# A change to a kernel

A Trainium2 kernel in raw Bass. Each change is traced through the code before it is run; then its result is given, and at the end why.

## The inputs

From the reference program:

~~~python
kernel_name = 'mk_xattn_ffn_d4_seqx_r8_530e8c'
~~~

The reference program's inputs, by name, type and shape:

~~~text
x: float32 [4, 256, 256]
itok_BxS_13_99985: int32 [4, 256]
ctx_2048: float32 [4, 256, 256]
L0_ffn_w1: float32 [682, 256]
L0_ffn_w3: float32 [682, 256]
L0_ffn_w2: float32 [256, 682]
L1_xattn_w: float32 [256]
L1_xattn_u: float32 [256]
L1_ffn_gate_weight: float32 [64, 256]
L1_ffn_inv_mapping: int32 [8, 8]
L1_ffn_mask_up_W: float32 [8, 256, 8]
L1_ffn_gate_W: float32 [8, 176, 256]
L1_ffn_gate_qa: float32 [8, 8, 8, 256]
L1_ffn_gate_qb: float32 [8, 8, 176, 8]
L1_ffn_gate_scale: float32 [8, 176]
L1_ffn_up_W: float32 [8, 176, 256]
L1_ffn_up_qa: float32 [8, 8, 8, 256]
L1_ffn_up_qb: float32 [8, 8, 176, 8]
L1_ffn_up_scale: float32 [8, 176]
L1_ffn_down_W: float32 [8, 256, 176]
L1_ffn_down_qa: float32 [8, 8, 8, 176]
L1_ffn_down_qb: float32 [8, 8, 256, 8]
L1_ffn_down_scale: float32 [8, 256]
L1_ffn_sh_gate_W: float32 [352, 256]
L1_ffn_sh_up_W: float32 [352, 256]
L1_ffn_sh_down_W: float32 [256, 352]
L2_xattn_Wq: float32 [256, 256]
L2_xattn_bq: float32 [256]
L2_xattn_Wkv: float32 [256, 512]
L2_xattn_bkv: float32 [512]
L2_xattn_Wp: float32 [256, 256]
L2_xattn_bp: float32 [256]
L2_ffn_w1: float32 [704, 256]
L2_ffn_w2: float32 [704, 256]
L2_ffn_w3: float32 [256, 704]
L3_xattn_Wq: float32 [256, 256]
L3_xattn_Wg: float32 [256, 256]
L3_xattn_bg: float32 [256]
L3_xattn_Wkv: float32 [512, 256]
L3_xattn_Wo: float32 [256, 256]
L3_ffn_gate_w: float32 [1024, 256]
L3_ffn_up_w: float32 [1024, 256]
L3_ffn_down_w: float32 [256, 1024]
~~~

## The kernel

This version passes the check below. Parts that the changes do not touch are left out, as marked.

~~~python
from contextlib import ExitStack
import math
import concourse.bass as bass
from concourse import mybir
ALU = mybir.AluOpType
ACT = mybir.ActivationFunctionType
AX = mybir.AxisListType
F32 = mybir.dt.float32
BF16 = mybir.dt.bfloat16
I32 = mybir.dt.int32
I16 = mybir.dt.int16
F16 = mybir.dt.float16
F32R = mybir.dt.float32r
P = 128
D = 256
KC = D // P
BATCH = 4
SEQ = 256
TOK = BATCH * SEQ
TT = TOK // P
HALF = 512
TH = TOK // HALF
# ... lines 23 to 44 left out
def build(nc, a, out, stop=None):
# ... lines 46 to 49 left out
    with ExitStack() as ctx:
        def sb(name, shape, dt=F32):
            return ctx.enter_context(nc.sbuf_tensor(name, shape, dt))
        def sem(name):
            return ctx.enter_context(nc.semaphore(name))
        ps = ctx.enter_context(nc.psum_tensor("ps", [P, 8, 512], F32))
        x_t = sb("x_t", [P, KC, TOK])
        xn_t = sb("xn_t", [P, KC, TOK])
        xc = sb("xc", [P, TH, KC, HALF])
        sq = sb("sq", [P, KC, HALF])
        sd = sb("sd", [P, TH, 4])
        rsd = sb("rsd", [P, TH, 4])
        rsd_diag = sb("rsd_diag", [P, 4, P])
        ctx_t = sb("ctx_t", [P, KC, TOK])
# ... lines 64 to 71 left out
        with nc.sbuf_tensor("arena", [P, ARENA * 256], F32) as arena:
# ... lines 73 to 81 left out
        class Cut:
            def __init__(self, kb):
                self.at = int(kb * 256)
            def __call__(self, shape, dt=F32, parts=P):
# ... lines 86 to 96 left out
                assert self.at <= ARENA * 256, self.at / 256
# ... lines 98 to 115 left out
        assert c.at / 256 <= 75
# ... lines 117 to 119 left out
        assert c.at / 256 <= 34
# ... lines 121 to 147 left out
        assert c.at / 256 <= late_at
        c = Cut(45.0625)
        slots = []
        for _ in range(2):
            slots.append(dict(
# ... lines 153 to 157 left out
        def part_weights(b):
            b.update(mainT=c([2, 2 * KC * P], F32R), restT=c([2, KC * PACK], F32R), qaT=c([2, KC * P], F32R))
        part_weights(slots[1])
# ... lines 161 to 170 stand in the diff
                  mr=c([TT, NE + 2]), wd=c([TT, NE]), wdT=c([TOK]), fl=c([TT, NE]), fm=c([TT, NE]),
                  gmx=c([TT * NF]), gt=c([TT, GATES]))
        moe = dict(xe=xc[:, 0], s=xc[:, 1], h=sq[:, 0, :], pack=sq[:, 1, :], wr=act_buf[:, :, :], sr=hid_buf[:, :, :],
                   aw=c([HALF]), xe_parts=c([TH, 2, KC, HALF], F32R))
        part_weights(slots[0])
        assert c.at / 256 <= 45.25
# ... lines 177 to 187 left out
        att_small = dict(amax=c([TT * HEADS]), inv=c([TT * HEADS]), sq=c([TT, HEADS]), sk=c([TT * HEADS]),
                         z=c([TT, HEADS]), rz=c([HEADS]), nm=c([3]), bias=c([3]), sv=c([KC]), vinv=c([KC]),
# ... lines 190 to 196 left out
        assert c.at / 256 <= late_at
# ... lines 198 to 200 left out
        assert c2.at / 256 <= k_end
# ... lines 202 to 209 left out
        assert c3.at / 256 <= late_at
# ... lines 211 to 214 left out
        bd = c([BATCH, KC, P])
        dd = c([BATCH, KC, P])
        bg = c([KC])
        lx_qmin = c([2, KC, SEQ])
        lx_q = c([2, KC, SEQ])
        lx_gate = c([2, KC, SEQ])
        lx_den = c([KC, SEQ])
        lx_o = c([2, KC, SEQ])
        wt_l3 = [c([KC, H3]), c([KC, H3]), c([8, D])]
        assert c.at / 256 <= late_at
# ... lines 225 to 234 left out
        dve_step, act_step, pool_step = sem("dve_step"), sem("act_step"), sem("pool_step")
        const_ready = sem("const_ready")
        load = {n: sem("load_" + n) for n in ("ctx", "x", "tid", "l0", "l1", "mu", "wku", "inv", "moe0", "moe1",
                                               "l2w", "l2x", "l2", "l3x", "bg", "l3")}
        turned, evac_act, evac_dve = sem("turned"), sem("evac_act"), sem("evac_dve")
        weights_fixed = sem("weights_fixed")
        x_ready = sem("x_ready")
        ln_mean, ln_xc, ln_sq, ln_var, ln_sd, ln_diag, ln_rows, xn_ready = (sem(n) for n in (
            "ln_mean", "ln_xc", "ln_sq", "ln_var", "ln_sd", "ln_diag", "ln_rows", "xn_ready"))
        hid_ready, act_ready, gated, hid_used, y_ready = (sem(n) for n in (
            "hid_ready", "act_ready", "gated", "hid_used", "y_ready"))
        xn_high, xn_low, hid_high, hid_low = (sem(n) for n in ("xn_high", "xn_low", "hid_high", "hid_low"))
# ... lines 247 to 253 stand in the diff
            "moe_masked", "moe_fixed", "moe_turn_a", "moe_turn_d", "moe_ev_act", "moe_ev_dve", "slots_clear"))
        moe_xh, moe_xl, moe_high = sem("moe_xh"), sem("moe_xl"), sem("moe_high")
        (moe_mu, moe_wrm, moe_srm, moe_xe, moe_wr, moe_sr, moe_a, moe_aw, moe_h, moe_s, moe_sm, moe_hg, moe_ad,
         moe_awd, moe_y, moe_x) = (sem(n) for n in (
             "moe_mu", "moe_wrm", "moe_srm", "moe_xe", "moe_wr", "moe_sr", "moe_a", "moe_aw", "moe_h", "moe_s",
             "moe_sm", "moe_hg", "moe_ad", "moe_awd", "moe_y", "moe_x"))
        pj_ready, pj_used, v_ready, qk_split, head_turned, head_copied = (sem(n) for n in (
            "pj_ready", "pj_used", "v_ready", "qk_split", "head_turned", "head_copied"))
        vn_ready, vn_turned, v_copied = sem("vn_ready"), sem("vn_turned"), sem("v_copied")
        att_s, att_max, att_bias, att_exp, att_v, att_o_used = (
            sem(n) for n in ("att_s", "att_max", "att_bias", "att_exp", "att_v", "att_o_used"))
        att_t = [sem(f"att_t{i}") for i in range(4)]
        att_rz = sem("att_rz")
        ot_turned, ot_copied, att_done = sem("ot_turned"), sem("ot_copied"), sem("att_done")
        lx_kv, lx_min_r, lx_exp_r, lx_kf, lx_v, lx_sum, lx_bd = (sem(n) for n in (
            "lx_kv", "lx_min_r", "lx_exp_r", "lx_kf", "lx_v", "lx_sum", "lx_bd"))
        lx_qg, lx_qmin_r, lx_act, lx_qf, lx_att, lx_or, lx_x = (sem(n) for n in (
            "lx_qg", "lx_qmin_r", "lx_act", "lx_qf", "lx_att", "lx_or", "lx_x"))
        xt_turned, xt_copied, xq_ready, xq_turned, xq_copied = (sem(n) for n in (
            "xt_turned", "xt_copied", "xq_ready", "xq_turned", "xq_copied"))
        res_copied = sem("res_copied")
        m_gu, m_act, m_mul, m_h, m_ht, m_htc, m_o, m_res = (sem(n) for n in (
            "m_gu", "m_act", "m_mul", "m_h", "m_ht", "m_htc", "m_o", "m_res"))
        stored = [sem("stored_even"), sem("stored_odd")]
        groups = []
        def turn_in(rows, nat, dst, wait, fixed):
# ... lines 280 to 286 left out
            for r0, ws in todo:
                turns = [(P, w, k * 256 + j * P, nat[0:w, r0 // P + j, k * P:(k + 1) * P])
                         for k in range(KC) for j, w in enumerate(ws)]
# ... lines 290 to 307 left out
        def tokens_turned(nat, dst, wait):
            for h in range(TH):
# ... lines 310 to 313 left out
        mark("x", lambda: tokens_turned(x_nat, x_t, (load["x"], 16)))
        mark("ctx", lambda: tokens_turned(ctx_nat, ctx_t, (load["ctx"], 16)))
# ... lines 316 to 320 left out
        mark("l1", lambda: three(w_l1, wt_l1, H1, (load["l1"], 16 * 5), 0))
# ... lines 322 to 335 left out
        by_dve = [g % 2 == 1 and not marks["l1"][0] <= g < marks["small"][1] and g < marks["l3"][0] for g in range(len(groups))]
# ... lines 337 to 360 left out
        def copy_out(eng, name, dve, part=None):
            for g in part_of(name, part):
                if by_dve[g] != dve:
                    continue
                eng.wait_ge(turned, g + 1)
                for dst, m, col, step, n in groups[g][1]:
                    k = dst.shape[1]
                    src = ps[0:m, 6 + g % 2, col:col + k * step].rearrange("p (k n) -> p k n", k=k)[:, :, 0:n]
                    if dve:
                        last = eng.tensor_copy(dst, src)
                    else:
                        last = eng.activation(dst, src, ACT.Copy)
                last.then_inc(evac_dve if dve else evac_act, 1)
        def std_ffn(name, wts, h):
            ch = chunks(h)
            return dict(name=name, n=len(ch), rows=[w for _, w in ch],
# ... lines 377 to 379 left out
        l0x = dict(name="l0x", n=4 * KC, rows=[P] * 4 * KC,
                   w1=lambda k, i: ctx_t[:, k, i * P:(i + 1) * P], w3=None,
                   w2=lambda i, o: ctx_t[:, i % KC, (i // KC) * SEQ + o * P:(i // KC) * SEQ + (o + 1) * P])
        l0 = std_ffn("l0", wt_l0, H0)
        l1 = std_ffn("l1", wt_l1, H1)
        l2 = std_ffn("l2", wt_l2, H2)
        unit = split_unit = 0
        for s in (l0x, l0, l1, l2):
            s["u0"], s["v0"] = unit, split_unit
            unit += TH * s["n"]
            s["split"] = s["name"] in SPLIT
            if s["split"]:
                split_unit += TH * s["n"]
        LN = dict(l0x=0, l0=1, wkv=2, l1=3, l2x=4, l2=5, l3x=6, l3=7)
        def ln_bank(name, h):
            return 4 if (name, h) in (("l0x", 0), ("l1", 0), ("l1", 1), ("l2", 0)) else 6
        INSIDE = dict(l0x=(("l0x", 1), ("l0", 0)), l0=(("l0", 1), ("wkv", 0)), l1=(None, ("l2x", 0)),
                      l2=(("l2", 1), ("l3x", 0)))
        def ln_steps(n):
            if n < 6:
                return dict(mean=0, xc=0, sq=1, var=1, sd=2, diag=2, rows=2, xn=2, parts=2)
# ... lines 401 to 406 stand in the diff
            return slice(h * HALF, (h + 1) * HALF)
        UNITS = TT * HEADS
        VALUES_LAG = 4
# ... lines 410 to 416 left out
        def _(sp):
# ... lines 418 to 428 left out
            for w, n in zip(w_l1, ("L1_ffn_sh_gate_W", "L1_ffn_sh_up_W", "L1_ffn_sh_down_W")):
                rows_in(w, a[n], load["l1"])
# ... lines 431 to 440 left out
            def load_slot(f, s):
# ... lines 442 to 446 left out
                for j, (w, qb, qa, sc) in enumerate((
# ... lines 448 to 469 left out
            sp.wait_ge(x_ready, 2 * LN["wkv"] + 2)
            for n, d in (("L1_xattn_w", wk["w"]), ("L1_xattn_u", wk["u"])):
                sp.dma_start(d, a[n].rearrange("(k p) -> p k", p=P),
                             allow_slow_non_contiguous=True).then_inc(load["wku"], 16)
# ... lines 474 to 487 left out
            sp.wait_ge(x_ready, 2 * LN["l2x"] + 2)
# ... lines 489 to 499 left out
            sp.wait_ge(x_ready, 2 * LN["l2"] + 2)
# ... lines 501 to 511 left out
        def _(pool):
            made = 0
            def step(ins):
                nonlocal made
                made += 1
                ins.then_inc(pool_step, 1)
                pool.wait_ge(pool_step, made)
# ... lines 519 to 524 left out
            pool.sem_inc(const_ready, 1)
# ... lines 526 to 546 left out
                step(pool.affine_select(out=rp, in_=rp, compare_op=ALU.not_equal, fill=1.0, base=-NK * m,
                                        pattern=[[0, 2], [-1, NK], [0, NR]], channel_multiplier=1))
            step(pool.iota(e_col[0:NE, :], pattern=[[0, 1]], base=0, channel_multiplier=1,
# ... lines 550 to 573 stand in the diff
                return pe.matmul(o, l, r, start=start, stop=stop)
# ... lines 575 to 581 stand in the diff
                    last = mm(ps[:, ln_bank(name, h), :], mean_w[:, :], x_t[:, k, tok(h)], k == 0, k == KC - 1)
                last.then_inc(ln_mean, 1)
            def ln_var_of(name, h):
# ... lines 585 to 597 left out
            def ffn(s, between=None):
                L = LN[s["name"]]
# ... lines 600 to 602 left out
                for h in range(TH):
# ... lines 604 to 606 left out
                    else:
                        pe.wait_ge(xn_ready, 2 * L + h + 1)
                        xs = [xn_t[:, :, :]]
                    norm = INSIDE[name][h]
                    def down(i):
# ... lines 612 to 619 left out
                        if i == 0:
                            pe.wait_ge(x_ready, 2 * L + h + 2)
# ... lines 622 to 627 left out
                    for i in range(s["n"]):
# ... lines 629 to 633 left out
                        for j, w in enumerate([s["w1"], s["w3"]] if s["w3"] else [s["w1"]]):
                            for k in range(KC):
                                for x in xs:
                                    last = mm(ps[0:r, b + j, :], w(k, i), x[:, k, tok(h)], k == 0 and x is xs[0],
# ... lines 638 to 672 left out
            ln_mean_of("wkv", 1)
            ln_var_of("wkv", 1)
            ln_rows_of("wkv", 1)
            pe.wait_ge(xn_ready, 2 * LN["wkv"] + 2)
            pe_turn(pe, "l1")
# ... lines 678 to 682 left out
            def turn_first(f, s):
                b = slots[s]
                pe.wait_ge(moe_fixed, f + 1)
                for k in range(KC):
                    turned(P, 1, k * P, b["qa"][:, k * P:(k + 1) * P])
                turned(PACK, 1, 320, b["dqa"][0:64, 0:PACK])
                turned(P, 1, 256, b["dqa"][0:64, PACK:]).then_inc(moe_turn_a, 1)
                for j in range(2):
                    for k in range(KC):
                        last = turned(P, 3, (2 * j + k) * P, b["main"][:, j, k * P:(k + 1) * P])
                last.then_inc(moe_turn_d, 1)
            def turn_second(f, s):
# ... lines 695 to 700 left out
                    turned(P, 3, k * P, b["d"][:, k, PACK:])
                for k in range(KC):
                    last = turned(PACK, 3, 256 + k * P, b["d"][:, k, 0:PACK])
# ... lines 704 to 713 stand in the diff
                    last = mm(ps[:, 0, t * NE:(t + 1) * NE], xn_t[:, k, t * P:(t + 1) * P], gw_t[:, k, :],
                              k == 0, k == KC - 1)
            last.then_inc(rt_logits, 1)
# ... lines 717 to 734 left out
            def correction(f, s, h):
                n = f * 2 + h
                g = [masked[0:GATES, s, j, tok(h)] for j in range(2)]
# ... lines 738 to 801 left out
            def unit(f, s, h, final):
# ... lines 803 to 807 left out
                if not final:
                    pe.wait_ge(moe_xe, f * 2 + (h + 2))
                    (turn_first, turn_second)[h](f + 1, 1 - s)
# ... lines 811 to 816 left out
            with pe.Fori(0, NF // 2 - 1) as pair:
                for s in range(2):
                    for h in range(TH):
                        unit(pair * 2 + s, s, h, False)
            for f in (NF - 2, NF - 1):
                for h in range(TH):
                    unit(f, f % 2, h, f == NF - 1)
            pe.wait_ge(moe_x, 2 * NF + 1)
            ffn(l1, sums(2, 0))
            ln_mean_of("l2x", 1)
            pe.wait_ge(load["l2w"], 16 * 4)
            for n in range(2 * TT):
                t = n % TT
                src, w, row = (xn_t, wq2, bq_row) if n >= TT else (ctx_t, wkv2, bk_row)
# ... lines 831 to 908 left out
            pe.wait_ge(x_ready, 2 * LN["l2"] + 2)
# ... lines 910 to 982 left out
            for h in range(TH):
                ln_mean_of("l3", h)
            for h in range(TH):
# ... lines 986 to 988 left out
                tokens_turned_back(xn_t, h)
            for h in range(TH):
                tokens_turned_back(x_t, h, lambda n: (xt_copied, n + 1))
# ... lines 992 to 1000 left out
            def gate_up(t):
# ... lines 1002 to 1004 left out
                for i in range(4):
                    j, c2_ = divmod(i, 2)
# ... lines 1007 to 1040 left out
        def _(act):
            def ln_sq_of(name, h):
                n = 2 * LN[name] + h
                act.wait_ge(ln_xc, n + 1)
                if n:
                    act.wait_ge(ln_var, n)
                act.activation(sq[:, :, :], xc[:, h], ACT.Square).then_inc(ln_sq, 1)
            def ln_sd_of(name, h):
                n = 2 * LN[name] + h
                act.wait_ge(ln_var, n + 1)
                act.activation(sd[:, h, :], ps[:, ln_bank(name, h) + 1, 0:4], ACT.Sqrt, bias=eps_col[:, :]
                               ).then_inc(ln_sd, 1)
            def ln_high(name, h):
                if name in SPLIT:
                    act.wait_ge(xn_ready, 2 * LN[name] + h + 1)
                    act.activation(xn_parts[name][0][:, :, tok(h)], xn_t[:, :, tok(h)], ACT.Copy).then_inc(xn_high, 1)
# ... lines 1057 to 1063 left out
            def ffn(s, func, scale=None):
                at = ln_steps(s["n"])
                for h in range(TH):
                    norm = INSIDE[s["name"]][h]
                    for i in range(s["n"]):
# ... lines 1069 to 1073 left out
                        act.activation(act_buf[0:r, u % 2, :], ps[0:r, 2 * (u % 2), :], func,
                                       scale=1.0 if scale is None else scale[0:r, :]).then_inc(act_ready, 1)
                        if s["split"] and i:
                            hidden_high(s, h, i - 1)
                        if norm and i == at["sq"]:
                            ln_sq_of(*norm)
                        if norm and i == at["sd"]:
                            ln_sd_of(*norm)
# ... lines 1082 to 1086 left out
            copy_out(act, "x", False)
            ln_sq_of("l0x", 0)
            copy_out(act, "ctx", False)
            ln_sd_of("l0x", 0)
# ... lines 1091 to 1111 stand in the diff
                act.activation(b["qaT"][:, 0, :], ps[:, 1, 0:256], ACT.Copy)
                act.activation(b["dqa_restT"][0:PACK], ps[0:PACK, 1, 320:384], ACT.Copy)
                act.activation(b["dqaT"], ps[:, 1, 256:320], ACT.Copy).then_inc(moe_ev_act, 1)
            def copy_second(f, s):
                b = slots[s]
                act.wait_ge(moe_turn_a, f * 2 + 2)
                act.activation(b["restT"][:, 0, :], ps[:, 1, 0:KC * PACK], ACT.Copy)
                act.activation(b["qbT"], ps[:, 1, 256:384], ACT.Copy)
# ... lines 1120 to 1131 stand in the diff
                           ACT.Copy).then_inc(rt_gates_sb, 1)
            def spread(f, s, h):
                n = f * 2 + h
# ... lines 1135 to 1155 left out
            with act.Fori(0, NF // 2 - 1) as pair:
                for s in range(2):
                    for h in range(TH):
                        unit(pair * 2 + s, s, h, False)
            for f in (NF - 2, NF - 1):
                for h in range(TH):
                    unit(f, f % 2, h, f == NF - 1)
            ffn(l1, ACT.Silu)
            ln_sq_of("l2x", 1)
            for n in range(2 * TT):
                t = n % TT
                if n == 2:
                    ln_sd_of("l2x", 1)
# ... lines 1169 to 1171 left out
                else:
                    act.activation(q_tok[:, t, :], ps[:, n % 4, 0:D], ACT.Copy, scale=1.0 / math.sqrt(HD)
# ... lines 1174 to 1182 left out
            def exponentials(u):
                t, i = divmod(u, HEADS)
# ... lines 1185 to 1187 left out
                act.activation(att_y[:, u % 4, :].rearrange("p (a b) -> p a b", a=2), ps[:, score_banks(u), :], ACT.Exp,
                               bias=att_small["bias"][:, u % 3:u % 3 + 1], scale=att_small["sq"][:, t, i:i + 1],
# ... lines 1190 to 1192 left out
            ln_sq_of("l2", 0)
            copy_out(act, "l2", False, (0, 2))
            ln_sd_of("l2", 0)
            ln_high("l2", 0)
            copy_out(act, "l2", False, (1, 2))
            ffn(l2, ACT.Sigmoid)
            copy_out(act, "lx", False)
            ln_sq_of("l3x", 1)
            for t in range(TT):
                if t == TT // 2:
                    ln_sd_of("l3x", 1)
# ... lines 1204 to 1209 left out
                act.activation(lx_exp[:, t % 2, :], lx_min[:, t % 2, :], ACT.Exp).then_inc(lx_exp_r, 1)
            act.wait_ge(load["bg"], 16)
            for b in range(BATCH):
                act.wait_ge(lx_qmin_r, b + 1)
                act.activation(lx_qmin[:, b % 2], lx_qmin[:, b % 2], ACT.Exp).then_inc(lx_act, 1)
# ... lines 1215 to 1217 left out
                for o in range(KC):
                    last = act.activation(lx_gate[:, b % 2, o, :], ps[:, 1, o * SEQ:(o + 1) * SEQ], ACT.Sigmoid,
                                          bias=bg[:, o:o + 1])
                last.then_inc(lx_act, 1)
                copy_out(act, "l3", False, (b, BATCH))
            for h in range(TH):
                ln_sq_of("l3", h)
                ln_sd_of("l3", h)
            for n in range(4, 8):
                h, k = divmod(n - 4, 2)
# ... lines 1228 to 1230 left out
            for n in range(4):
                h, k = divmod(n, 2)
                act.wait_ge(xq_turned, n + 1)
                act.activation(xq_t[:, k, tok(h)], ps[:, 4 + k, :], ACT.Copy).then_inc(xq_copied, 1)
# ... lines 1235 to 1251 left out
        def _(dve):
            made = 0
            def step(ins):
                nonlocal made
                made += 1
                ins.then_inc(dve_step, 1)
                dve.wait_ge(dve_step, made)
            TS, TTN, STT = dve.tensor_scalar, dve.tensor_tensor, dve.scalar_tensor_tensor
            def b3(v, n):
                return v.unsqueeze(2).to_broadcast([P, v.shape[1], n])
            def ln_xc_of(name, h):
                dve.wait_ge(ln_mean, 2 * LN[name] + h + 1)
                b = ln_bank(name, h)
                TTN(xc[:, h], x_t[:, :, tok(h)], ps[:, b:b + 1, :].to_broadcast([P, KC, HALF]), ALU.subtract
                    ).then_inc(ln_xc, 1)
            def ln_diag_of(name, h):
                n = 2 * LN[name] + h
                dve.wait_ge(ln_sd, n + 1)
                step(dve.reciprocal(rsd[:, h, :], sd[:, h, :]))
                if n:
                    dve.wait_ge(ln_rows, n)
                TTN(rsd_diag[:, :, :], ident[:, :].unsqueeze(1).to_broadcast([P, 4, P]),
                    rsd[:, h, :].unsqueeze(2).to_broadcast([P, 4, P]), ALU.mult).then_inc(ln_diag, 1)
            def ln_xn_of(name, h):
                dve.wait_ge(ln_rows, 2 * LN[name] + h + 1)
# ... lines 1277 to 1288 stand in the diff
                    return TTN(x_t[:, :, tok(h)], y, x_t[:, :, tok(h)], ALU.add)
                return STT(x_t[:, :, tok(h)], y, scalar, x_t[:, :, tok(h)], ALU.mult, ALU.add)
            def ln_low(name, h):
                if name in SPLIT:
                    dve.wait_ge(xn_high, 2 * SPLIT[name] + h + 1)
                    high, low = xn_parts[name]
                    TTN(low[:, :, tok(h)], xn_t[:, :, tok(h)], high[:, :, tok(h)], ALU.subtract).then_inc(xn_low, 1)
            def hidden_low(s, h, i):
# ... lines 1297 to 1299 left out
                TTN(parts[0:r, v % 3, 1, :], hid_buf[0:r, u % 2, :], parts[0:r, v % 3, 0, :], ALU.subtract
                    ).then_inc(hid_low, 1)
            def ffn(s, gate, y_scale=None, between=None):
                at = ln_steps(s["n"])
                for h in range(TH):
                    norm = INSIDE[s["name"]][h]
                    for i in range(s["n"]):
# ... lines 1307 to 1319 left out
                        if norm and i == at["xc"]:
                            ln_xc_of(*norm)
                        if norm and i == at["diag"]:
                            ln_diag_of(*norm)
                        if norm and i == at["xn"]:
                            ln_xn_of(*norm)
# ... lines 1326 to 1330 left out
                    add_y(h, y_scale).then_inc(x_ready, 1)
            def ternary(ws, h, st, tmp, wait, n):
# ... lines 1333 to 1336 left out
                def piece(i):
                    if i == 0:
                        dve.wait_ge(*wait)
                        step(dve.memset(st, 0.0))
                    if i < len(parts):
                        w, r, col = parts[i]
                        ins = dve.tensor_reduce(st[0:r, col:col + 1], w, AX.XY if len(w.shape) == 3 else AX.X,
                                                ALU.add, apply_absolute_value=True)
                        if i == len(parts) - 1:
                            ins.then_inc(tern_part, 1)
                        else:
                            step(ins)
                    if i == TERN_SUM + 1:
                        dve.wait_ge(tern_sum, n)
                        step(dve.tensor_reduce(st[:, 8:11], ps[:, 7, 0:6].rearrange("p (a b) -> p a b", b=2), AX.X,
                                               ALU.add))
                        step(TS(st[:, 8:11], st[:, 8:11], 1.0 / (h * D), None, ALU.mult))
                        if n == 2:
                            step(TS(st[:, 8:11], st[:, 8:11], 1e-8, None, ALU.add))
                        step(TS(st[:, 12:15], st[:, 8:11], 0.5, None, ALU.mult))
                        step(TS(st[:, 16:19], st[:, 8:11], -0.5, None, ALU.mult))
                        step(TTN(st[:, 20:21], st[:, 9:10], st[:, 10:11], ALU.mult))
                    at = {TERN_SUM + 1: [0], TERN_SUM + 2: [1], TERN_SUM + 3: [2, 3], TERN_SUM + 4: [4]}
                    for j in at.get(i, []):
                        w, r, col = parts[j]
                        i_ = col // 2
                        t = tmp[0:r, 0:w.free_size() if callable(w.free_size) else w.free_size]
                        if len(w.shape) == 3:
                            t = t.rearrange("p (a b) -> p a b", a=w.shape[1])
                        step(TS(t, w, st[0:r, 16 + i_:17 + i_], None, ALU.is_lt))
                        step(STT(w, w, st[0:r, 12 + i_:13 + i_], t, ALU.is_gt, ALU.subtract))
                    if i == TERN_SUM + 4:
                        dve.sem_inc(weights_fixed, 1)
                return piece
            def mx_quant(v, power, scale, back, n, step):
                qf = power.rearrange("p (a b) -> p a b", b=MX_BLOCK)
                flat = v.rearrange("p a b -> p (a b)")
                step(dve.tensor_reduce(scale, v, AX.X, ALU.max, apply_absolute_value=True))
                step(TS(scale, scale, 1.0 / MX_MAX, 1e-30, ALU.mult, ALU.max))
                step(dve.reciprocal(back, scale))
                step(TTN(v, v, b3(back, MX_BLOCK), ALU.mult))
                step(TS(power.bitcast(I32), flat.bitcast(I32), 0x7F800000, None, ALU.bitwise_and))
                step(TS(qf, qf, 2.0 ** -6, 1.5 * 2.0 ** 20, ALU.max, ALU.mult))
                step(TTN(v, v, qf, ALU.add))
                step(TTN(v, v, qf, ALU.subtract))
                return TTN(v, v, b3(scale, MX_BLOCK), ALU.mult)
            copy_out(dve, "x", True)
            dve.wait_ge(evac_act, 2)
            dve.wait_ge(evac_dve, 2)
            dve.sem_inc(x_ready, 2)
            ln_xc_of("l0x", 0)
            copy_out(dve, "ctx", True)
            ln_diag_of("l0x", 0)
            ln_xn_of("l0x", 0)
            dve.wait_ge(load["tid"], 16)
            for e in range(1, 4):
                step(TS(ge_mask[:, e - 1, :], tid, float(e * TOKENS_PER_EXPERT), None, ALU.is_ge))
            step(TS(tok_mask[:, 0, :], ge_mask[:, 0, :], -1.0, 1.0, ALU.mult, ALU.add))
            step(TTN(tok_mask[:, 1, :], ge_mask[:, 0, :], ge_mask[:, 1, :], ALU.subtract))
            step(TTN(tok_mask[:, 2, :], ge_mask[:, 1, :], ge_mask[:, 2, :], ALU.subtract))
            step(dve.tensor_copy(tok_mask[:, 3, :], ge_mask[:, 2, :]))
            def gate_l0x(h, i, r, s, ga, up, hid):
                step(TTN(hid, ga, s, ALU.mult))
                return TTN(hid, hid, tok_mask[:, i // KC, tok(h)], ALU.mult)
            ffn(l0x, gate_l0x, between=ternary(w_l0, H0, tern_s[0], tern_tmp, (load["l0"], 16 * 5), 1))
            copy_out(dve, "l0", True)
# ... lines 1403 to 1449 stand in the diff
                for j in range(2):
                    v = b["qb"][:, 64 * j:64 * j + 64]
                    TS(v, v, b["s_main"][:, j:j + 1], None, ALU.mult)
                v = b["qb_rest"][0:PACK]
                TS(v, v, b["s_rest"][0:PACK], None, ALU.mult)
                v = b["d"][:, :, 0:64]
                TTN(v, v, b["s_down"].unsqueeze(2).to_broadcast([P, KC, 64]), ALU.mult).then_inc(moe_fixed, 1)
            def copy_first(f, s):
# ... lines 1458 to 1461 left out
                TTN(b["mainT"][:, 1, :], ps[:, 3, :], b["mainT"][:, 0, :], ALU.subtract)
                dve.wait_ge(moe_ev_act, f * 2 + 1)
                TTN(b["qaT"][:, 1, :], ps[:, 1, 0:256], b["qaT"][:, 0, :], ALU.subtract).then_inc(moe_ev_dve, 1)
            def copy_second(f, s):
                b = slots[s]
                dve.wait_ge(moe_turn_d, f * 2 + 2)
                dve.tensor_copy(b["dT"], ps[:, 3, 0:256])
                dve.tensor_copy(b["packT"][0:PACK], ps[0:PACK, 3, 256:512])
# ... lines 1470 to 1477 stand in the diff
            dve.tensor_copy(rep_r[g], rep[g])
            dve.tensor_copy(sc_rep_r[g], sc_rep[g])
            step(dve.tensor_copy(mu_parts[g, 0], mu_t[g]))
            step(TTN(mu_parts[g, 1], mu_t[g], mu_parts[g, 0], ALU.subtract))
# ... lines 1482 to 1484 left out
            step(TS(iv[:, 1, :], iv[:, 0, :], 0.0, float(NE), ALU.is_lt, ALU.mult))
            step(TTN(iv[:, 0, :], iv[:, 0, :], iv[:, 1, :], ALU.add))
            step(TS(iv[:, 2, :], iv[:, 0, :], 0.0, float(NE - 1), ALU.max, ALU.min))
            dve.wait_ge(const_ready, 1)
            step(TS(esel[0:NE, :], iv[:, 2, :], e_col[0:NE, :], None, ALU.is_equal))
            copy_first(0, 0)
            dve.wait_ge(rt_logits, 1)
            lg = ps[:, 0, :].rearrange("p (t e) -> p t e", e=NE)
            R = rt
            step(dve.tensor_reduce(R["mx"], lg, AX.X, ALU.max))
# ... lines 1495 to 1501 stand in the diff
            step(dve.memset(R["sc"][:, :, NE:NE + 2], -1.0))
            for t in range(TT):
# ... lines 1504 to 1507 left out
            STT(R["wd"], R["mr"][:, :, 0:NE], -2.0, R["sc"][:, :, 0:NE], ALU.is_equal, ALU.mult).then_inc(rt_wd, 1)
# ... lines 1509 to 1511 left out
            step(dve.tensor_reduce(R["gt"][:, :, NE:GATES], R["fl"].rearrange("p t (f k) -> p t f k", k=NK), AX.X, ALU.add))
            step(TS(R["fm"], R["fl"], 0.0, -1e9, ALU.is_equal, ALU.mult))
            step(TTN(R["fm"], R["fm"], R["fl"], ALU.add))
# ... lines 1515 to 1521 stand in the diff
                R["fm"].rearrange("p t (f k) -> p t f k", k=NK),
                R["gmx"].rearrange("p (t f) -> p t f", f=NF).unsqueeze(3).to_broadcast([P, TT, NF, NK]),
                ALU.mult).then_inc(rt_gt, 1)
            dve.wait_ge(rt_gates_sb, 1)
            step(TTN(gate_parts[0:GATES, 1, :].rearrange("p (a b) -> p a b", a=2), ps[0:GATES, 1:3, :],
                     gate_parts[0:GATES, 0, :].rearrange("p (a b) -> p a b", a=2), ALU.subtract))
            def mask_gates(f, s):
                TS(masked[0:GATES, s], gate_parts[0:GATES], group_mask[0:GATES, bass.ds(f, 1)], None, ALU.mult
                   ).then_inc(moe_masked, 1)
            def corrected(f, s, h):
# ... lines 1532 to 1534 left out
                TTN(moe["xe"], ps[:, 0:2, :], xn_t[:, :, tok(h)], ALU.add).then_inc(moe_xe, 1)
            def x_low(f, s, h):
                dve.wait_ge(moe_xh, f * 2 + (h + 1))
                parts = moe["xe_parts"]
                TTN(parts[:, h, 1], moe["xe"], parts[:, h, 0], ALU.subtract).then_inc(moe_xl, 1)
# ... lines 1540 to 1554 left out
            def unit(f, s, h, final, round_):
# ... lines 1556 to 1585 left out
                TTN(x_t[:, :, tok(h)], ps[:, 5:7, :], x_t[:, :, tok(h)], ALU.add).then_inc(moe_x, 1)
                if h == 1 and round_ is not None:
                    fold_scales(f + 2, s, round_)
            dve.sem_inc(moe_x, 1)
# ... lines 1590 to 1595 left out
            with dve.Fori(0, NF // 2 - 1) as pair:
                for s in range(2):
                    for h in range(TH):
# ... lines 1599 to 1601 left out
            for f in (NF - 2, NF - 1):
                for h in range(TH):
                    unit(f, f % 2, h, f == NF - 1, None)
                    tern2((f - NF + 2) * TH + h + 1)
            dve.sem_inc(weights_fixed, 1)
# ... lines 1607 to 1609 left out
            ffn(l1, gate_std, between=lambda i: tern2(TERN_SUM + i) if i else None)
            ln_xc_of("l2x", 1)
            A = att_small
            ln_diag_of("l2x", 1)
            ln_xn_of("l2x", 1)
            def split_heads(is_q, h):
# ... lines 1616 to 1622 left out
                step(TS(s_, amax, 1.0 / 127.0, 1e-8, ALU.mult, ALU.max))
                step(dve.reciprocal(inv, s_))
                step(TTN(v, v, b3(inv, HD), ALU.mult))
                if is_q:
                    step(TS(v, v, ROUND, None, ALU.add))
                    for c_ in range(3):
                        last = TS(o[:, :, c_, :], v, ROUND, None, ALU.subtract)
                else:
                    step(TS(v, v, ROUND, ROUND, ALU.add, ALU.subtract))
                    step(TTN(v, v, b3(s_, HD), ALU.mult))
                    step(dve.tensor_copy(o[:, :, 0, :], v))
                    step(TTN(v, v, o[:, :, 0, :], ALU.subtract))
                    step(dve.tensor_copy(o[:, :, 1, :], v))
                    last = TTN(o[:, :, 2, :], v, o[:, :, 1, :], ALU.subtract)
# ... lines 1637 to 1653 left out
            TS(vn_t, v_t, ROUND, None, ALU.subtract).then_inc(vn_ready, 1)
# ... lines 1655 to 1665 left out
            def row_bias(u):
# ... lines 1667 to 1669 left out
                dve.tensor_reduce(A["nm"][:, b:b + 1], ps[:, score_banks(u), :], AX.XY, ALU.max, negate=True
                                  ).then_inc(att_max, 1)
                dve.wait_ge(att_max, u + 1)
                TS(A["bias"][:, b:b + 1], A["nm"][:, b:b + 1], A["sq"][:, t, i:i + 1],
                   math.log(255.0), ALU.mult, ALU.add).then_inc(att_bias, 1)
            def tile_out(t):
                dve.wait_ge(att_v, (t + 1) * HEADS)
                dve.reciprocal(A["rz"], A["z"][:, t, :]).then_inc(att_rz, 1)
# ... lines 1678 to 1686 left out
            for n in range(4):
                h, k = divmod(n, 2)
                dve.wait_ge(ot_turned, n + 1)
                TS(o_t[:, k, tok(h)], ps[:, n, :], A["sv"][:, k:k + 1], None, ALU.mult).then_inc(ot_copied, 1)
            for h in range(TH):
# ... lines 1692 to 1697 left out
                last.then_inc(x_ready, 1)
# ... lines 1699 to 1708 left out
            for t in range(TT):
# ... lines 1710 to 1715 left out
                TS(lx_min[:, t % 2, :], ps[:, t % 2, 0:D], 0.0, None, ALU.min).then_inc(lx_min_r, 1)
                dve.wait_ge(lx_exp_r, t + 1)
                STT(kf[:, t, :], ps[:, t % 2, 0:D], 0.0, lx_exp[:, t % 2, :], ALU.max, ALU.add).then_inc(lx_kf, 1)
# ... lines 1719 to 1724 left out
            dve.sem_inc(lx_bd, 1)
# ... lines 1726 to 1731 left out
            def query_features(b):
# ... lines 1733 to 1735 left out
                STT(lx_q[:, b % 2], ps[:, 0, :].rearrange("p (k t) -> p k t", k=KC), 0.0, lx_qmin[:, b % 2], ALU.max,
                    ALU.add).then_inc(lx_qf, 1)
            query_negative(0)
            query_features(0)
            for b in range(BATCH):
# ... lines 1741 to 1754 left out
                TTN(xb, ps[:, 4, :].rearrange("p (k t) -> p k t", k=KC), xb, ALU.add).then_inc(lx_x, 1)
                if b % 2:
                    dve.wait_ge(lx_x, b + 1)
                    dve.sem_inc(x_ready, 1)
# ... lines 1759 to 1783 left out
            def result(t):
# ... lines 1785 to 1787 left out
                TTN(res[:, t % 2, :], ps[:, 6, 0:D], x_tok[:, t, :], ALU.add).then_inc(m_res, 1)
# ... lines 1789 to 1817 left out
~~~

## The check

Each version is built for the chip and then run in the instruction-level simulator with its race detector on. The run must end, and the outputs must be finite and agree with the reference within bounds. A version can fail by a data race, a semaphore race, a deadlock, NaN or inf, wrong values, a read of memory that it has not written, or a refusal by the build. The simulator fills memory that was never written with NaN and refuses most reads of bytes that still belong to an earlier tile.

## Change 1, to the kernel above

~~~diff
--- before.py
+++ after.py
@@ -161,10 +161,10 @@
         assert c.at / 256 <= 75.5
         tern_tmp2 = Cut(45.0625)([6 * D])
         c = Cut(0)
-        wk = dict(w=c([KC]), u=c([KC]), wb=c([SEQ]), o=c([BATCH, SEQ + 1]), p=c([BATCH, SEQ + 1]),
-                  q=c([BATCH, SEQ + 1]), e1=c([BATCH, SEQ]), e2=c([BATCH, SEQ]), ev=c([BATCH, SEQ]),
-                  no=c([BATCH, SEQ]), e3=c([BATCH, SEQ]), e4=c([BATCH, SEQ]), num=c([BATCH, SEQ]),
-                  den=c([BATCH, SEQ]))
+        wk = dict(w=c([KC]), u=c([KC]),
+                  **{n: c([KC, 2, SEQ + 1]) for n in ("o", "p", "q")},
+                  **{n: c([KC, 2, SEQ]) for n in ("e1", "e2", "ev", "no", "e3", "e4", "num", "den")})
+        assert c.at / 256 <= 45.0625
         c = Cut(0)
         masked = Cut(0)([2, 2, TOK], F32R)
         rt = dict(mx=c([TT]), sum=c([TT]), e=c([TT, NE]), sc=c([TT, NE + 2]), top=c([TT, 8]),
@@ -247,7 +247,9 @@
         tern_part, tern_sum = sem("tern_part"), sem("tern_sum")
         mx_step = sem("mx_step")
         exp_in, exp_out = sem("exp_in"), sem("exp_out")
-        wk_o, wk_e2, wk_p, wk_num = (sem(n) for n in ("wk_o", "wk_e2", "wk_p", "wk_num"))
+        wk_o, wk_no, wk_arg, wk_e2, wk_e3, wk_exp, wk_ev, wk_p, wk_den, wk_inv, wk_sum, wk_num = (sem(n) for n in (
+            "wk_o", "wk_no", "wk_arg", "wk_e2", "wk_e3", "wk_exp", "wk_ev", "wk_p", "wk_den", "wk_inv", "wk_sum",
+            "wk_num"))
         rt_logits, rt_wd, rt_wdt, rt_wdt_sb, rt_flat, rt_gt, rt_gatest, rt_gates_sb = (sem(n) for n in (
             "rt_logits", "rt_wd", "rt_wdt", "rt_wdt_sb", "rt_flat", "rt_gt", "rt_gatest", "rt_gates_sb"))
         moe_masked, moe_fixed, moe_turn_a, moe_turn_d, moe_ev_act, moe_ev_dve, slots_clear = (sem(n) for n in (
@@ -401,6 +403,10 @@
             if n == 6:
                 return dict(mean=1, xc=1, sq=2, var=2, sd=3, diag=3, rows=4, xn=5, parts=5)
             return dict(mean=1, xc=1, sq=2, var=3, sd=4, diag=4, rows=5, xn=6, parts=7)
+        def piece(n):
+            h, k = divmod(n, KC)
+            kk, vv, xx = (t[:, k, tok(h)].rearrange("p (b s) -> p b s", b=2) for t in (xn_t, ctx_t, x_t))
+            return k, kk, vv, xx, {a: t[:, k] for a, t in wk.items() if a not in ("w", "u")}
         def head_by_dve(n):
             return n >= 2 * HEADS - 14 and n % 2 == 1
         def tok(h):
@@ -550,24 +556,44 @@
                            allow_small_or_imprecise_dtypes=True))
             step(pool.memset(mu_t[NE:GATES, :], 0.0))
             pool.sem_inc(const_ready, 1)
+            def decays(n):
+                k, kk, vv, xx, W = piece(n)
+                pool.wait_ge(wk_o, n + 1)
+                pool.tensor_tensor(W["e2"], kk, W["o"][:, :, 1:SEQ + 1], ALU.subtract).then_inc(wk_e2, 1)
+                pool.wait_ge(wk_no, n + 1)
+                pool.tensor_tensor(W["e3"], W["o"][:, :, 0:SEQ], W["no"], ALU.subtract).then_inc(wk_e3, 1)
+            def inputs(n):
+                k, kk, vv, xx, W = piece(n)
+                pool.wait_ge(wk_exp, 4 * n + 2)
+                pool.tensor_tensor(W["ev"], W["e2"], vv, ALU.mult).then_inc(wk_ev, 1)
+                pool.wait_ge(wk_exp, 4 * n + 4)
+                step(pool.tensor_tensor(W["no"], W["e4"], vv, ALU.mult))
+            def numerator(n):
+                k, kk, vv, xx, W = piece(n)
+                pool.wait_ge(wk_p, n + 1)
+                step(pool.tensor_tensor(W["num"], W["e3"], W["p"][:, :, 0:SEQ], ALU.mult))
+                step(pool.tensor_tensor(W["num"], W["num"], W["no"], ALU.add))
+                pool.wait_ge(wk_inv, n + 1)
+                pool.tensor_tensor(W["num"], W["num"], W["e1"], ALU.mult).then_inc(wk_num, 1)
             pool.wait_ge(x_ready, 2 * LN["wkv"] + 2)
+            for n in (0, 1):
+                decays(n)
+            for n in (0, 1):
+                inputs(n)
             for b in slots:
                 step(pool.memset(b["rest"], 0.0))
                 step(pool.memset(b["qb_rest"], 0.0))
                 step(pool.memset(b["dqa"], 0.0))
                 step(pool.memset(b["s_rest"], 0.0))
             pool.sem_inc(slots_clear, 1)
-            W = wk
-            for k in range(KC):
-                kk = xn_t[:, k, :].rearrange("p (b s) -> p b s", b=BATCH)
-                vv = ctx_t[:, k, :].rearrange("p (b s) -> p b s", b=BATCH)
-                pool.wait_ge(wk_o, k + 1)
-                pool.tensor_tensor(W["e2"], kk, W["o"][:, :, 1:SEQ + 1], ALU.subtract).then_inc(wk_e2, 1)
-                pool.wait_ge(exp_out, 4 * k + 4)
-                pool.wait_ge(wk_p, k + 1)
-                step(pool.tensor_tensor(W["num"], W["e3"], W["p"][:, :, 0:SEQ], ALU.mult))
-                step(pool.tensor_tensor(W["ev"], W["e4"], vv, ALU.mult))
-                pool.tensor_tensor(W["num"], W["num"], W["ev"], ALU.add).then_inc(wk_num, 1)
+            for n in (0, 1):
+                numerator(n)
+            for n in (2, 3):
+                decays(n)
+            for n in (2, 3):
+                inputs(n)
+            for n in (2, 3):
+                numerator(n)
         @block.tensor
         def _(pe):
             def mm(o, l, r, start, stop):
@@ -575,7 +601,7 @@
             def ln_mean_of(name, h):
                 L = LN[name]
                 n = 2 * L + h
-                pe.wait_ge(x_ready, 2 * L + (2 if name == "l1" else h + 1))
+                pe.wait_ge(x_ready, 2 * L + h + 1)
                 if n:
                     pe.wait_ge(ln_xc, n)
                 for k in range(KC):
@@ -704,10 +730,9 @@
                 last.then_inc(moe_turn_d, 1)
             for h in range(TH):
                 ln_mean_of("l1", h)
-            turn_first(0, 0)
-            for h in range(TH):
                 ln_var_of("l1", h)
                 ln_rows_of("l1", h)
+            turn_first(0, 0)
             pe.wait_ge(xn_ready, 2 * LN["l1"] + 2)
             for t in range(TT):
                 for k in range(KC):
@@ -1091,21 +1116,39 @@
             ffn(l0x, ACT.Silu)
             copy_out(act, "l0", False)
             ffn(l0, ACT.Silu, tern_s[0][:, 8:9])
+            def decays(n):
+                k, kk, vv, xx, W = piece(n)
+                act.wait_ge(wk_arg, 2 * n + 1)
+                act.activation(W["e1"], W["e1"], ACT.Exp).then_inc(wk_exp, 1)
+                act.wait_ge(wk_e2, n + 1)
+                act.activation(W["e2"], W["e2"], ACT.Exp).then_inc(wk_exp, 1)
+                act.wait_ge(wk_e3, n + 1)
+                act.activation(W["e3"], W["e3"], ACT.Exp).then_inc(wk_exp, 1)
+                act.wait_ge(wk_arg, 2 * n + 2)
+                act.activation(W["e4"], W["e4"], ACT.Exp).then_inc(wk_exp, 1)
+            def inverse(n):
+                k, kk, vv, xx, W = piece(n)
+                act.wait_ge(wk_den, n + 1)
+                act.activation(W["e1"], W["den"], ACT.Ln).then_inc(act_step, 1)
+                act.wait_ge(act_step, n + 1)
+                act.activation(W["e1"], W["e1"], ACT.Exp, scale=-1.0).then_inc(wk_inv, 1)
             ln_sq_of("wkv", 1)
+            decays(0)
             ln_sd_of("wkv", 1)
-            copy_out(act, "l1", False)
+            decays(1)
+            copy_out(act, "l1", False, (0, 2))
+            inverse(0)
+            inverse(1)
+            decays(2)
+            copy_out(act, "l1", False, (1, 2))
             copy_out(act, "small", False)
-            for k in range(KC):
-                for j, names in enumerate((("e1", "e2"), ("e3", "e4"))):
-                    for i, nm in enumerate(names):
-                        if nm == "e2":
-                            act.wait_ge(wk_e2, k + 1)
-                        else:
-                            act.wait_ge(exp_in, 3 * k + (1 if nm == "e1" else 3))
-                        act.activation(wk[nm], wk[nm], ACT.Exp).then_inc(exp_out, 1)
-            for h in range(TH):
-                ln_sq_of("l1", h)
-                ln_sd_of("l1", h)
+            decays(3)
+            inverse(2)
+            ln_sq_of("l1", 0)
+            inverse(3)
+            ln_sd_of("l1", 0)
+            ln_sq_of("l1", 1)
+            ln_sd_of("l1", 1)
             def copy_first(f, s):
                 b = slots[s]
                 act.wait_ge(moe_turn_a, f * 2 + 1)
@@ -1120,12 +1163,12 @@
                 act.activation(b["qb_restT"], ps[:, 1, 384:384 + PACK], ACT.Copy).then_inc(moe_ev_act, 1)
             copy_first(0, 0)
             copy_second(0, 0)
-            act.wait_ge(exp_in, 7)
+            act.wait_ge(exp_in, 1)
             act.activation(rt["e"], rt["e"], ACT.Exp).then_inc(exp_out, 1)
             act.wait_ge(rt_wdt, 1)
             act.activation(rt["wdT"][0:NE, :].rearrange("p (a b) -> p a b", a=2), ps[0:NE, 1:3, :], ACT.Copy
                            ).then_inc(rt_wdt_sb, 1)
-            act.wait_ge(exp_in, 8)
+            act.wait_ge(exp_in, 2)
             act.activation(rt["fm"], rt["fm"], ACT.Exp).then_inc(exp_out, 1)
             act.wait_ge(rt_gatest, 1)
             act.activation(gate_parts[0:GATES, 0, :].rearrange("p (a b) -> p a b", a=2), ps[0:GATES, 1:3, :],
@@ -1277,12 +1320,6 @@
                 b = ln_bank(name, h) + 1
                 TTN(xn_t[:, :, tok(h)], xc[:, h], ps[:, b:b + 1, :].to_broadcast([P, KC, HALF]), ALU.mult
                     ).then_inc(xn_ready, 1)
-            def layer_norm(name):
-                for h in range(TH):
-                    ln_xc_of(name, h)
-                for h in range(TH):
-                    ln_diag_of(name, h)
-                    ln_xn_of(name, h)
             def add_y(h, scalar=None):
                 y = ps[:, 4:6, :]
                 if scalar is None:
@@ -1403,47 +1440,68 @@
             def gate_l0(h, i, r, s, ga, up, hid):
                 return STT(hid, up, tern_s[0][0:r, 20:21], s, ALU.mult, ALU.mult)
             ffn(l0, gate_l0)
-            ln_xc_of("wkv", 1)
-            ln_diag_of("wkv", 1)
-            ln_xn_of("wkv", 1)
-            dve.wait_ge(load["wku"], 32)
-            W = wk
-            for k in range(KC):
-                kk = xn_t[:, k, :].rearrange("p (b s) -> p b s", b=BATCH)
-                vv = ctx_t[:, k, :].rearrange("p (b s) -> p b s", b=BATCH)
-                xx = x_t[:, k, :].rearrange("p (b s) -> p b s", b=BATCH)
-                w, u = W["w"][:, k:k + 1], W["u"][:, k:k + 1]
+            def maxima(n):
+                k, kk, vv, xx, W = piece(n)
+                w, u = wk["w"][:, k:k + 1], wk["u"][:, k:k + 1]
                 o0, o1 = W["o"][:, :, 0:SEQ], W["o"][:, :, 1:SEQ + 1]
-                p0, q0 = W["p"][:, :, 0:SEQ], W["q"][:, :, 0:SEQ]
-                step(dve.memset(W["wb"], 0.0))
-                step(TS(W["wb"], W["wb"], w, None, ALU.add))
-                step(dve.memset(W["o"][:, :, 0:1], -1e38))
-                step(dve.memset(W["p"][:, :, 0:1], 0.0))
-                step(dve.memset(W["q"][:, :, 0:1], 0.0))
-                for b in range(BATCH):
-                    step(dve.tensor_tensor_scan(o1[:, b, :], W["wb"], kk[:, b, :], -1e38, ALU.add, ALU.max))
+                for b in range(2):
+                    step(dve.tensor_tensor_scan(o1[:, b, :], w.to_broadcast([P, SEQ]), kk[:, b, :], -1e38, ALU.add, ALU.max))
                 dve.sem_inc(wk_o, 1)
-                step(STT(W["e1"], o0, w, o1, ALU.add, ALU.subtract))
-                dve.sem_inc(exp_in, 1)
-                step(STT(W["no"], kk, u, o0, ALU.add, ALU.max))
-                step(TTN(W["e3"], o0, W["no"], ALU.subtract))
-                step(STT(W["e4"], kk, u, W["no"], ALU.add, ALU.subtract))
-                dve.sem_inc(exp_in, 2)
-                dve.wait_ge(exp_out, 4 * k + 2)
-                step(TTN(W["ev"], W["e2"], vv, ALU.mult))
-                for b in range(BATCH):
-                    step(dve.tensor_tensor_scan(W["p"][:, b, 1:], W["e1"][:, b, :], W["ev"][:, b, :], 0.0,
-                                                ALU.mult, ALU.add))
+                STT(W["no"], kk, u, o0, ALU.add, ALU.max).then_inc(wk_no, 1)
+                STT(W["e1"], o0, w, o1, ALU.add, ALU.subtract).then_inc(wk_arg, 1)
+                dve.wait_ge(wk_no, n + 1)
+                STT(W["e4"], kk, u, W["no"], ALU.add, ALU.subtract).then_inc(wk_arg, 1)
+            def states(n):
+                k, kk, vv, xx, W = piece(n)
+                dve.wait_ge(wk_exp, 4 * n + 2)
+                for b in range(2):
                     step(dve.tensor_tensor_scan(W["q"][:, b, 1:], W["e1"][:, b, :], W["e2"][:, b, :], 0.0,
                                                 ALU.mult, ALU.add))
-                dve.sem_inc(wk_p, 1)
-                dve.wait_ge(exp_out, 4 * k + 4)
-                step(TTN(W["den"], W["e3"], q0, ALU.mult))
-                step(TTN(W["den"], W["den"], W["e4"], ALU.add))
-                step(dve.reciprocal(W["den"], W["den"]))
-                dve.wait_ge(wk_num, k + 1)
-                step(TTN(W["num"], W["num"], W["den"], ALU.mult))
-                TTN(xx, xx, W["num"], ALU.add).then_inc(x_ready, 1)
+                dve.wait_ge(wk_exp, 4 * n + 4)
+                step(TTN(W["den"], W["e3"], W["q"][:, :, 0:SEQ], ALU.mult))
+                TTN(W["den"], W["den"], W["e4"], ALU.add).then_inc(wk_den, 1)
+                dve.wait_ge(wk_ev, n + 1)
+                for b in range(2):
+                    last = dve.tensor_tensor_scan(W["p"][:, b, 1:], W["e1"][:, b, :], W["ev"][:, b, :], 0.0,
+                                                  ALU.mult, ALU.add)
+                    if b == 0:
+                        step(last)
+                last.then_inc(wk_p, 1)
+                dve.wait_ge(wk_p, n + 1)
+            def outputs(n):
+                k, kk, vv, xx, W = piece(n)
+                dve.wait_ge(wk_inv, n + 1)
+                step(TTN(W["ev"], W["den"], W["e1"], ALU.mult))
+                dve.wait_ge(wk_num, n + 1)
+                step(STT(W["ev"], W["ev"], 2.0, W["num"], ALU.subtract, ALU.mult))
+                last = TTN(xx, xx, W["ev"], ALU.subtract)
+                if k == KC - 1:
+                    last.then_inc(x_ready, 1)
+                else:
+                    step(last)
+            ln_xc_of("wkv", 1)
+            dve.wait_ge(load["wku"], 32)
+            for k in range(KC):
+                step(dve.memset(wk["o"][:, k, :, 0:1], -1e38))
+                step(dve.memset(wk["p"][:, k, :, 0:1], 0.0))
+                step(dve.memset(wk["q"][:, k, :, 0:1], 0.0))
+            maxima(0)
+            ln_diag_of("wkv", 1)
+            maxima(1)
+            ln_xn_of("wkv", 1)
+            states(0)
+            states(1)
+            outputs(0)
+            maxima(2)
+            outputs(1)
+            maxima(3)
+            states(2)
+            ln_xc_of("l1", 0)
+            states(3)
+            outputs(2)
+            ln_diag_of("l1", 0)
+            outputs(3)
+            ln_xn_of("l1", 0)
             def fold_scales(f, s, round_):
                 b = slots[s]
                 dve.wait_ge(load[f"moe{s}"], round_ * SLOT_LOADED + SLOT_LOADED)
@@ -1470,8 +1528,10 @@
                 dve.wait_ge(moe_ev_act, f * 2 + 2)
                 TTN(b["restT"][:, 1, :], ps[:, 1, 0:KC * PACK], b["restT"][:, 0, :], ALU.subtract
                     ).then_inc(moe_ev_dve, 1)
+            ln_xc_of("l1", 1)
             fold_scales(0, 0, 0)
-            layer_norm("l1")
+            ln_diag_of("l1", 1)
+            ln_xn_of("l1", 1)
             dve.wait_ge(*copied(marks["small"][1] - 1))
             dve.wait_ge(const_ready, 2)
             g = slice(0, GATES)
@@ -1495,7 +1555,7 @@
             step(TTN(R["e"], lg, b3(R["mx"], NE), ALU.subtract))
             dve.sem_inc(exp_in, 1)
             copy_second(0, 0)
-            dve.wait_ge(exp_out, 9)
+            dve.wait_ge(exp_out, 1)
             step(dve.tensor_reduce(R["sum"], R["e"], AX.X, ALU.add))
             step(dve.reciprocal(R["sum"], R["sum"]))
             step(TTN(R["sc"][:, :, 0:NE], R["e"], b3(R["sum"], NE), ALU.mult))
@@ -1515,7 +1575,7 @@
             step(dve.tensor_reduce(R["gmx"], fm, AX.X, ALU.max))
             step(TTN(fm, fm, b3(R["gmx"], NK), ALU.subtract))
             dve.sem_inc(exp_in, 1)
-            dve.wait_ge(exp_out, 10)
+            dve.wait_ge(exp_out, 2)
             step(dve.tensor_reduce(R["gmx"], fm, AX.X, ALU.add))
             step(dve.reciprocal(R["gmx"], R["gmx"]))
             TTN(R["gt"][:, :, 0:NE].rearrange("p t (f k) -> p t f k", k=NK),
~~~

### Trace

1. Diff in order.
 - `wk`: `wb` is dropped, and the rest are reshaped to `[KC, 2, SEQ(+1)]` in the arena from 0.
 - Semaphores: `wk_no, wk_arg, wk_e3, wk_exp, wk_ev, wk_den, wk_inv, wk_sum` are added.
 - `piece(n)`: a view by half and channel chunk.
 - Pool: `decays`, `inputs`, `numerator`, with the slot memsets between them.
 - PE: the `x_ready` threshold of l1's mean becomes `2L+h+1`; l1's variance and rows move before `turn_first`; banks 4 and 5.
 - ACT: `decays` and `inverse` (Ln, then Exp with scale -1), uses `act_step`, and splits `copy_out` of l1.
 - `exp_in`/`exp_out` thresholds are renumbered to 1 and 2.
 - DVE: `layer_norm` is removed; `maxima`, `states`, `outputs` are added and interleaved with the wkv and l1 norms.

2. Space. w and u take 2+2 floats. o, p, q take 3 x 2 x 2 x 257 = 3084. Eight others take 8 x 1024 = 8192. The total is 11280 floats, 45120 bytes, or 44.06 KiB. The new assert allows 45.0625 KiB. The old layout held the same twelve sizes plus 256 floats for `wb`, so the region shrinks. Closed.

3. Indexing. n=0 is (h0,k0), n=1 (h0,k1), n=2 (h1,k0), n=3 (h1,k1). `t[:, k]` is [P,2,257] or [P,2,256]; the token views split 512 into 2 x 256. Pieces 0 and 2 share bytes, as do 1 and 3. Column 0 of o, p and q is set once by the memsets for both k, and scans write columns 1 onward only, so the seeds survive into pieces 2 and 3.

4. `x_ready`. It is 6 after l0. `outputs(1)` has k=1 and raises it to 7, when both k chunks of half 0 are updated; `outputs(3)` raises it to 8. `ln_mean_of("l1", 0)` waits 7 and h=1 waits 8, and each reads only its own half. The lowered threshold matches the new order.

5. Could the waits form a cycle? DVE `maxima(0)` needs xn of half 0, made inside l0. It gives `wk_o` 1, `wk_no` 1, `wk_arg` 1 and 2. Pool then gives `wk_e2` 1 and `wk_e3` 1; ACT `decays(0)` reaches `wk_exp` 4, then `ln_sd_of("wkv", 1)`, which DVE's `ln_diag_of` needs. `maxima(1)` feeds `decays(1)`, `wk_exp` 8. Pool `inputs(0)` waits 2 and 4, `inputs(1)` waits 6 and 8. DVE `states(0)` needs `wk_exp` 4 and `wk_ev` 1. ACT `inverse(0)` needs `wk_den` 1. No cycle in the first round.

6. Last round. ACT runs `decays(2)`, copies, `decays(3)`, `inverse(2)`, `ln_sq_of("l1", 0)`, `inverse(3)`, `ln_sd_of("l1", 0)`. DVE issues `maxima(3)` before `states(2)`, then `ln_xc_of("l1", 0)` and `states(3)`. `outputs(2)` needs `wk_num` 3; Pool passes `inputs(3)` at `wk_exp` 16 first, and ACT gives that before `inverse(2)`. `ln_diag_of("l1", 0)` needs `ln_sd` 7, which follows `inverse(3)`, whose `wk_den` 4 precedes it on DVE. No cycle here either.

7. Rotation of buffers. Does `maxima(2)` overwrite `no`, `e1` or `e4` of piece 0 while Pool's `numerator(0)` reads `no` and `e1`? `outputs(0)` comes first and holds `dve.wait_ge(wk_num, n + 1)`, so the Pool reads are complete. Pool's `ev` for piece 2 waits `wk_exp` 10, which depends on `maxima(2)`, issued after the stepped `ev` update of `outputs(0)`. Closed.

8. `no` inside a piece. Pool's `W["no"] = e4 * vv` follows `wk_exp >= 4n+4`; that Exp waited `wk_arg` 2n+2, raised by the instruction that read the old `no`. Pool's own read in `e3` completed before `wk_e3`, which ACT also waited for. Closed.

9. `e1` inside a piece. It holds three things in turn: the argument, the decay, then the reciprocal. Who last reads the decay, and is ACT's overwrite after that reader? DVE in `states(n)`: the q scans read `W["e1"]` and are stepped; then `TTN(W["den"], W["den"], W["e4"], ALU.add).then_inc(wk_den, 1)`; then `dve.wait_ge(wk_ev, n + 1)`; only then `dve.tensor_tensor_scan(W["p"][:, b, 1:], W["e1"][:, b, :], W["ev"][:, b, :], ...)` for b=0 and 1. ACT in `inverse(n)`: `act.wait_ge(wk_den, n + 1)` and `act.activation(W["e1"], W["den"], ACT.Ln)`. The overwrite is released before the p scans are issued.

10. Does anything else order that overwrite after the p scans? Their completion is carried by DVE's step on b=0 and by `wk_p`. `wk_p` is waited only by Pool's `numerator` and by DVE. `numerator` itself waits `wk_inv`, ACT's result, so it cannot gate ACT. Before `inverse(0)`, ACT has `copy_out(act, "l1", False, (0, 2))`, which waits `turned`; PE issues that turn after `xn_ready` 6, raised before `states(0)`. That may delay ACT but orders nothing after the scans.

11. Trip n=1: ACT finishes `inverse(0)` and waits `wk_den` 2. DVE raises it and goes on to two p scans of 256 elements on e1[k1]. ACT writes Ln(den) over all 512 columns at the same time. The Trainium skill's overview says engines run in parallel and synchronise only through semaphores, so write and read are unordered. n=2 and n=3 repeat this. The fault is in every trip, and a scan that loses would use ln(den) as a decay.

12. Remaining arithmetic. r = exp(-ln den), then `(den*r - 2) * (num*r)` subtracted from x, which is a Newton correction of the right sign. den is at least about 1, since one of e3, e4 is exp(0) and q is at least about 1 once e3 leads. No NaN arises here.

13. `act_step` thresholds n+1 run 1, 2, 3, 4 in order if nothing raises it elsewhere; any other use would be in omitted lines. The renumbered `exp_in`/`exp_out` start from 0, since the old eight wkv Exps no longer count, so 1 and 2 fit.

14. PSUM for l1. Half 1's variance writes bank 5 only after `ln_sq` 8, which needs `ln_xc_of("l1", 1)`, issued after `ln_xn_of("l1", 0)` has read bank 5. DVE is strict FIFO by the skill's TensorE page. `turn_first` uses banks 1 and 3. Closed.

15. Weighing: space, cycles, rotation and norm order hold. The one fault found is the missing order between DVE's p scans reading `e1` and ACT's Ln writing it, present from the first `inverse`. A race detector should meet it before any output comparison; wrong values would be the later symptom. The forecast is a data race on SBUF.

Verdict before the run: it fails with a data race (chance of passing: 6 in 100).

### Result

The version failed with a data race.

~~~text
RaceCondition: Single-core race (core 0)
WRITE(arena) without proper synchronization with prior op READ(arena) which is DVE instruction #145, but this WRITE is only synchronized with DVE instructions through #144.
Prior Instruction I-6411 : DVE TensorScalarPtr wait:S[wk_ev]>=1 out=[dt.float32@arena_set+1033:[[40192, 128], [1, 256]]] in=[dt.float32@arena_set+3088:[[40192, 128], [1, 256]], 0, dt.float32@arena_set+5136:[[40192, 128], [1, 256]]] op0=AluOpType.mult reverse0=False op1=AluOpType.add reverse1=False apply_transpose=False is_tensor_scalar_addr=False is_scalar_tensor_tensor=True is_tensor_tensor_scan=True negate_second_output=False  update:S[dve_step]++1
Current Instruction I-5094 : ACT Activation wait:S[wk_den]>=1 out=[dt.float32@arena_set+3088:[[40192, 128], [1, 512]]] in=[dt.float32@arena_set+10256:[[40192, 128], [1, 512]], 0, 1, 0] func=ActivationFunctionType.Ln  update:S[act_step]++1
~~~

## Trying a fix

Step 9 found it: DVE #145 is the b=0 `p` scan reading `e1` at +3088; ACT's Ln writes those 512 columns, ordered only through #144, the `den` add raising `wk_den`. `inverse` must also await `wk_p`, which covers both `p` scans in all four pieces.

~~~diff
--- before.py
+++ after.py
@@ -1130,4 +1130,5 @@
                 k, kk, vv, xx, W = piece(n)
                 act.wait_ge(wk_den, n + 1)
+                act.wait_ge(wk_p, n + 1)
                 act.activation(W["e1"], W["den"], ACT.Ln).then_inc(act_step, 1)
                 act.wait_ge(act_step, n + 1)
~~~

`wk_p` reaches n + 1 only after both `p` scans, so Ln can no longer overwrite their decay. Those scans need `wk_ev`, fed by ACT's own `decays(n)`, which precedes `inverse(n)`, and by nothing from `inverse(n)`; no cycle appears. No space or count changes. The remaining risk is a fault the first race hid, such as another use of `act_step` in left-out lines or a hazard in the overlaid arena. Passing is likely. Chance of passing: 84 in 100.

The patched version passed the check.

The pass confirms that waiting for `wk_p` orders the `Ln` after both `p` scans; the patched version was not run on a chip. The fault is cured, not hidden. The patch gives up the overlap of `inverse(n)` with those scans, which `e1` as the destination cannot allow. The worries in the forecast about `act_step` and the overlaid arena did not show in this check. No other printed line needs the same repair.

## Why change 1 failed

An overwrite must be ordered after every read of the old value has ended; a wait that shows only that the new input is ready is not enough. The skill's overview gives the basis: unsynced concurrent access to the same memory is a hazard. A chip is exposed too: a late scan would take ln(den) or 1/den as decay (not run). The earlier kernel was protected because `dve.reciprocal` worked in `den`, and ACT never reused `e1`.

The trace in hindsight. The real cause was found: step 9 decided it, and step 10 excluded the other orders. Step 2 is false in "the same twelve sizes": w, u, o, p, q and eight others are thirteen; the 11280 floats and 45120 bytes stand. Step 1 says that the rest of `wk` is reshaped to `[KC, 2, SEQ(+1)]`, but `w` and `u` keep `[KC]`, as step 2 counts them. Step 9 says that `e1` holds three things; it holds four, since ln(den) stands in it between the decay and the reciprocal. Step 13 left any other uses of `act_step` to omitted lines, and the `ln_sq` wait of step 14 is also omitted; for this code and check, the pass of the patched version, which keeps both, settles them, along with the cycles, rotation and Newton form. The races at n=1, 2 and 3 in step 11 follow from the code but were not reported. No second fault showed.

To carry over. When a scratch buffer is reused for a later value, list every reader of the old value and check that the overwrite is ordered after each of them, directly or through a chain of waits, and not merely after the new value's input is ready.
